# A change to a kernel

A Trainium2 kernel in Tile. Each change is traced through the code before it is run; then its result is given, and at the end why.

## The inputs

The reference program's inputs, by name, type and shape:

~~~text
x: float32 [32, 128, 512]
cond_1024: float32 [32, 512]
itok_BxS_2_50255: int32 [32, 128]
L0_cond_router_w: float32 [8, 512]
L0_cond_router_t_w: float32 [8, 512]
L0_cond_router_bias: float32 [8]
L0_cond_sw1: float32 [1024, 512]
L0_cond_sw3: float32 [1024, 512]
L0_cond_sw2: float32 [512, 1024]
L0_cond_rw1: float32 [8, 256, 512]
L0_cond_rw2: float32 [8, 512, 256]
L0_ffn_Wp1: float32 [512, 128]
L0_ffn_bp1: float32 [128]
L0_ffn_Wp2: float32 [128, 8]
L0_ffn_bp2: float32 [8]
L0_ffn_W1: float32 [8, 512, 1024]
L0_ffn_b1: float32 [8, 1024]
L0_ffn_W2: float32 [8, 1024, 512]
L0_ffn_b2: float32 [8, 512]
L0_ffn_Wo: float32 [512, 512]
L0_ffn_bo: float32 [512]
L1_cond_time_maa_k: float32 [512]
L1_cond_time_maa_r: float32 [512]
L1_cond_w_recept: float32 [512, 512]
L1_cond_w_key: float32 [16, 512, 1024]
L1_cond_w_value: float32 [16, 1024, 512]
L1_ffn_wf: float32 [512, 512]
L1_ffn_uf: float32 [512, 512]
L1_ffn_bf: float32 [512]
L1_ffn_wi: float32 [512, 512]
L1_ffn_ui: float32 [512, 512]
L1_ffn_bi: float32 [512]
L1_ffn_wc: float32 [512, 512]
L1_ffn_uc: float32 [512, 512]
L1_ffn_bc: float32 [512]
L1_ffn_wo: float32 [512, 512]
L1_ffn_uo: float32 [512, 512]
L1_ffn_bo: float32 [512]
L1_ffn_in_c: float32 [512]
~~~

## The kernel

This version passes the check below. Parts that the changes do not touch are left out, as marked.

~~~python
from contextlib import ExitStack, contextmanager, nullcontext
import concourse.bass as bass
import concourse.tile as tile
from concourse import mybir
from concourse._compat import with_exitstack
from concourse.masks import make_identity, make_upper_triangular
F32 = mybir.dt.float32
I32 = mybir.dt.int32
U32 = mybir.dt.uint32
FR = mybir.dt.float32r
BF = mybir.dt.bfloat16
F16 = mybir.dt.float16
# ... lines 13 to 15 left out
PSUM = bass.MemoryType.PSUM
DRAM = bass.MemoryType.DRAM
P = 128
D = 512
KD = D // P
NB = 32
N = NB * P
GB = 4
NG = NB // GB
GT = GB * P
# ... lines 26 to 30 left out
KF = F1 // P
HR = 256
# ... lines 33 to 42 left out
def tile_kernel(ctx: ExitStack, tc: tile.TileContext, a: dict, out: bass.AP):
    nc = tc.nc
    def mm(ps, lhsT, rhs, start, stop):
        nc.tensor.matmul(ps, lhsT=lhsT, rhs=rhs, start=start, stop=stop)
    def shifted(pool, n, by=SHIFT, **kw):
        return pool.tile([P, n + (LINE if by == SHIFT else by)], FR, **kw)[:, by : by + n]
    def split(hi, lo, src):
        first = nc.scalar.copy(hi, src).ins
        done = nc.vector.tensor_tensor(lo, src, hi.bitcast(F32), ALU.subtract).ins
        last_split[:] = first, done
        return done
    last_split, last_product, later = [], [], []
    def queue_behind(ins, other):
        tc.add_manual_dep(
            ins, other.name,
            mybir.DependencyInfo(mybir.DependencyClass.NoSync, mybir.DependencyReason.DATA),
            reason="issue_after",
        )
    def hold_back():
        while later:
            queue_behind(later.pop(), last_product[0])
    @contextmanager
    def behind(both):
        with tc.issue_after(both[0]), tc.issue_after(both[1]):
            yield
    def mm3(ps, left, right, kd, start=True, stop=True):
        last = 3 * kd - 1
        for k in range(kd):
            for n, (hl, hr) in enumerate(((0, 0), (0, 1), (1, 0))):
                done = nc.tensor.matmul(
# ... lines 73 to 77 left out
    dram = ctx.enter_context(tc.tile_pool(name="dram", bufs=1, space=DRAM))
# ... lines 79 to 84 left out
    xk_d = dram.tile([N, D], F32, tag="xk", name="xk_d")
    sh_d = dram.tile([(NG // 2 + 1) * GT, D], F32, tag="sh", name="sh_d")
    o_d = dram.tile([NBLK * P, D], F32, tag="o", name="o_d")
    res_d = dram.tile([NSLOT + P, D], F32, tag="res", name="res_d")
    const = ctx.enter_context(tc.tile_pool(name="const", bufs=1))
    ident = const.tile([P, P], F32, name="ident")
# ... lines 91 to 131 left out
    with ExitStack() as sa:
# ... lines 133 to 143 left out
        KEPT = KF * (NG // 2)
        sw_raw, sw_hl, x_raw, xhl = {}, {}, {}, {}
        act_split = []
# ... lines 147 to 152 left out
        def split_sw(n, which=range(3)):
            if n >= KEPT:
                c = n % KF
                if n < KEPT + KF:
                    if c % 2 == 0:
                        kept_u[c // 2] = wh.tile([P, 2, 2, 2, KD, P], FR, tag="w", name=f"kept_u{c}")
                    if c % 4 == 0:
                        kept_d[c // 4] = dn_p.tile([P, 4, 2, D], FR, tag="d", name=f"kept_d{c}")
                sw_hl[n] = kept_u[c // 2][:, c % 2], kept_d[c // 4][:, c % 4]
            if n < KEPT + KF:
                if n not in sw_hl:
                    up = swu.tile([P, 2, 2, KD, P], FR, tag="u", name=f"swu_{n}")
                    sw_hl[n] = up, swd.tile([P, 2, D], FR, tag="d", name=f"swd_{n}")
                up, dn = sw_hl[n]
                for w in which:
                    raw = sw_raw[n].pop(w)
                    if w < 2:
                        split(up[:, 0, w], up[:, 1, w], raw.rearrange("p (k f) -> p k f", k=KD))
                    else:
                        split(dn[:, 0], dn[:, 1], raw)
# ... lines 173 to 178 left out
        def split_x(g):
            if g < NG:
                xhl[g] = []
                for k, raw in enumerate(x_raw.pop(g)):
                    t = xh.tile([P, 2, GT], FR, tag="x", name=f"xhl_{g}_{k}")
                    split(t[:, 0], t[:, 1], raw)
                    xhl[g].append(t)
        def shared(groups, pools, hook, done, mid=None, before_last=None, more=False):
            tp, ps_acc, ps_mm = pools
            acts, accs = {}, {}
            def up(n):
# ... lines 190 to 192 left out
                for w in range(2):
                    ps.append(ps_mm.tile([P, GT], F32, tag="mm", name=f"p{w}_{n}"))
# ... lines 195 to 217 left out
            first, last = groups[0] * KF, (groups[-1] + 1) * KF - 1
# ... lines 219 to 236 left out
        with ExitStack() as s0:
# ... lines 238 to 245 left out
            def turn_x(i, pool, tag, bufs=2):
                if i < NBLK:
                    x = xg.pop(i)
                    pt = ps_x.tile([P, KD, P], F32, tag="t", name=f"ptx_{i}")
# ... lines 250 to 262 left out
            rt = srt.enter_context(tc.tile_pool(name="rt", bufs=1, side="right", **kw))
# ... lines 264 to 271 left out
            ps_mm = s_mm.enter_context(tc.tile_pool(name="ps_mm0", bufs=3, space=PSUM, side="right", **kw))
# ... lines 273 to 295 left out
            ones = rtile([P, P], "ones")
            nc.gpsimd.memset(ones, 1.0)
# ... lines 298 to 308 left out
            nc.vector.tensor_scalar(down, iota_q[:, :E0], -1.0, float(E0), ALU.mult, ALU.add)
            rwa = rtile([P, KD, 2 * E0], "rwa", FR)
            rwb = rtile([P, KD, 2 * E0], "rwb", FR)
            nc.vector.memset(rwb.bitcast(F32), 0.0)
            nc.vector.tensor_copy(rwb[:, :, :E0], rw)
            nc.vector.tensor_copy(rwa[:, :, :E0], rw)
            nc.vector.tensor_tensor(rwa[:, :, E0:], rw, rwa[:, :, :E0].bitcast(F32), ALU.subtract)
            zt = rtile([2 * E0, NG, GT], "zt")
            def seq_bias():
                sum_ = None
                for k in range(KD):
                    pr = rtile([P, NB, E0], f"pr_{k}")
                    nc.vector.tensor_tensor(
                        pr,
                        condT[:, k, :].unsqueeze(2).to_broadcast([P, NB, E0]),
                        rtw[:, k, :].unsqueeze(1).to_broadcast([P, NB, E0]),
                        ALU.mult,
                    )
                    if k > 0:
                        nc.vector.tensor_tensor(pr, pr, sum_, ALU.add)
                    sum_ = pr
# ... lines 330 to 336 stand in the diff
                    xrs[i] = rt.tile([P, GT], F32, tag="xrr", bufs=6, name=f"xr_{g}_{k}")
                    with tc.issue_after(first_loads):
                        nc.sync.dma_start(out=xrs[i], in_=a["x"][g][:, k, :])
            def router(i):
                g, k = divmod(i, KD)
                if g == 0:
                    xk = xhl[0][k]
                else:
                    xk = rt.tile([P, 2, GT], FR, tag="xr", bufs=2, name=f"xrhl_{g}_{k}")
# ... lines 346 to 355 stand in the diff
                    g, j = divmod(b, GB)
                    nc.tensor.transpose(ps[:, b, :], zt[:, g, bass.ts(j, P)], ident[: 2 * E0, : 2 * E0])
                nc.vector.tensor_tensor(z, ps[:, :, :E0], tbias, ALU.add)
                nc.vector.tensor_tensor(z, z, ps[:, :, E0:], ALU.add)
            def places(flags, n, pre):
                ps = ps_r.tile([P, NB, n], F32, tag="r", name=f"{pre}_all")
                mm(ps, ones_h, flags, True, True)
# ... lines 363 to 375 left out
                mm(ps, upper_h, flags, True, True)
# ... lines 377 to 379 left out
            def parts(v, pre, shape):
# ... lines 381 to 388 left out
                nc.vector.tensor_scalar(hi, hi, 1.0 / P, None, ALU.mult)
                return hi, lo
            def invert(out, his, los, nblk, pre):
# ... lines 392 to 394 left out
                for m, (hi, lo, b) in enumerate(pairs):
# ... lines 396 to 398 left out
                    nc.vector.tensor_scalar(
                        oi, iota_h[:, :nblk], hi, token[:, b : b + 1], ALU.is_equal, ALU.mult
                    )
                    mm(ps, oq, oi, m == 0, m == len(pairs) - 1)
# ... lines 403 to 436 left out
                before = rtile([P, E0, E0], "before")
# ... lines 438 to 486 left out
            def slots():
                e_i = rtile([P, NB], "e_i", I32)
                nc.vector.tensor_scalar(e_i, tok, E1 - 1, None, ALU.bitwise_and)
                nc.vector.tensor_scalar(e_i, e_i, 5099 % E1, None, ALU.mult)
# ... lines 491 to 502 left out
                nc.vector.tensor_tensor(at, at, oh, ALU.mult)
# ... lines 504 to 508 left out
                nc.vector.scalar_tensor_tensor(d, e_f, float(CAP), pos1, ALU.mult, ALU.add)
                nc.vector.tensor_scalar(d, d, -1.0 - NSLOT, None, ALU.add)
                nc.vector.tensor_tensor(d, d, keep, ALU.mult)
# ... lines 512 to 520 left out
            def store(g, accs):
                for j in range(GB):
                    ends = g == NG // 2 - 1
                    pool, tag, bufs = (raw_p, "raw", 6) if ends else (tp, "sh", 2)
                    sh = pool.tile([P, D], F32, tag=tag, bufs=bufs, name=f"sh_{g}_{j}")
                    nc.scalar.copy(sh, accs[j])
                    b = g * GB + j
                    (nc.sync if ends else nc.scalar).dma_start(out=sh_d[b * P : (b + 1) * P, :], in_=sh)
            steps = []
            NR = NG * KD
            def cut(m):
                return min(NR, KD + (NR - KD) * (m - 3) // 13) if m > 2 else 0
# ... lines 533 to 538 stand in the diff
                        fetch_r(i)
# ... lines 540 to 545 stand in the diff
                    return
                if g == 1 and c % 2 == 0 and c < 6:
                    kind = list(BIAS)[c // 2]
                    with tc.issue_after(last_load[0]):
                        nc.sync.dma_start(out=bias_d[:, bass.ts(BIAS[kind], KD)], in_=a[kind][:, KD * D :])
# ... lines 551 to 562 left out
                m, total = (g - 2) * KF + c - 5, 2 * KF - 6
                for n in range(2 * E0 * m // total, min(2 * E0 * (m + 1) // total, 2 * E0)):
                    e, w = divmod(n, 2)
                    for h in range(2):
                        s = bass.ts(2 * e + h, D)
                        raw = fetch(a[("rw1", "rw2")[w]][:, s], f"rraw_{n}_{h}")
                        split(r12[w][:, 0, s], r12[w][:, 1, s], raw)
                if g == 3 and c == KF - 2:
                    for i in range(3):
                        take(i)
            split_sw(0, (0,))
            split_x(0)
            split_sw(0, (1, 2))
            steps += [slots(), choose()]
            def first_turns():
                nonlocal ps_x, ps_u
                s_mm.close()
                R = dict(space=PSUM, side="right", **kw)
                ps_x = s1.enter_context(tc.tile_pool(name="ps_x", bufs=2, **R))
                ps_u = s1.enter_context(tc.tile_pool(name="ps_u", bufs=2, **R))
# ... lines 583 to 594 stand in the diff
            def know(i, *behind):
                with ExitStack() as order:
                    for ins in behind:
                        order.enter_context(tc.issue_after(ins))
                    cols[i] = first_col(i)
            def r_up(i):
                x, e = xb.pop(i), cols.pop(i)
                pu = ps_u.tile([P, HR], F32, tag="u", name=f"pur_{i}")
                last_pe[:] = [
# ... lines 604 to 610 stand in the diff
                pt = ps_h.tile([P, HR // P, P], F32, tag="t", name=f"pth_{i}")
                for k in range(HR // P):
                    last_pe[:] = [nc.tensor.transpose(pt[:, k, :], u[:, bass.ts(k, P)], ident).ins]
                h = bx.tile([P, 2, HR // P, P], FR, tag="hb" if i < NFULL else "hbm", name=f"hbr_{i}")
                split(h[:, 0], h[:, 1], pt)
                hb[i] = (h, e)
            def r_down(i):
                h, e = hb.pop(i)
                po = ps_o.tile([P, D], F32, tag="o", name=f"por_{i}")
                last_pe[:] = [
# ... lines 621 to 627 stand in the diff
            def maybe(n):
                last_pe.clear()
                with tc.If(used > pairs[n][0]):
                    for i in pairs[n]:
                        know(i, *last_pe)
# ... lines 633 to 640 left out
                last_pe.clear()
            know(0)
            for i in range(NFULL + 1):
# ... lines 644 to 652 left out
                if i < NFULL:
                    with behind(loads[1:3]) if i == FIRST - 3 else nullcontext():
                        turn_h(i)
                if i + 1 < NFULL:
                    know(i + 1, *last_pe, *(loads[:1] if i == FIRST - 3 else ()))
                if i == FIRST - 4:
                    engines = (nc.tensor, nc.scalar, nc.vector, nc.sync)
                    with tc.issue_after(last_pe[0]), behind(last_split):
# ... lines 661 to 674 left out
                if step == 0 and 0 <= n < len(pairs) - 1:
                    maybe(n)
                if i == NFULL - 16:
# ... lines 678 to 684 stand in the diff
        srw.close()
        wh = sw_.enter_context(tc.tile_pool(name="wh", bufs=4, side="right", **kw))
        wg = sw_.enter_context(tc.tile_pool(name="wg", bufs=3, side="right", **kw))
        wbc = sw_.enter_context(tc.tile_pool(name="wbc", bufs=4, side="right", **kw))
        po_p = sw_.enter_context(tc.tile_pool(name="po_p", bufs=1, side="right", **kw))
# ... lines 690 to 692 left out
        ones = po_p.tile([P, P], F32, name="ones2")
        nc.gpsimd.memset(ones, 1.0)
# ... lines 695 to 698 left out
        os_, shs = {}, {}
        def get_o(b, cp, bufs):
            o = []
            for n, idx in enumerate((s0_i, s1_i)):
                o.append(cp.tile([P, D], F32, tag=f"o{n}", bufs=bufs, name=f"o{n}_{b}"))
# ... lines 704 to 707 left out
            if b < NG // 2 * GB or b >= NB - GB:
                r = b if b < NG // 2 * GB else b - NB + GB + NG // 2 * GB
                shs[b] = cp.tile([P, D], F32, tag="sh", bufs=2 * bufs if bufs > 1 else 1, name=f"shc_{b}")
                nc.sync.dma_start(out=shs[b], in_=sh_d[r * P : (r + 1) * P, :])
            o.append(cp.tile([P, KD, P], F32, tag="xc", bufs=bufs, name=f"xc_{b}"))
# ... lines 713 to 725 stand in the diff
            nc.scalar.dma_start(out=hid_d[part][i], in_=o1)
            nc.gpsimd.tensor_copy(hl[:, :, b], hid[:, :, P - 1])
            for k in range(KD):
                nc.vector.scalar_tensor_tensor(
                    x[:, k, :], hid[:, k, :], bo3[:, k : k + 1], x[:, k, :], ALU.add, ALU.add
                )
            nc.sync.dma_start(out=xh_d[part][i], in_=x.rearrange("p k q -> p (k q)"))
        def where(b):
            return divmod(b, PARTS[0])
        def policy(b0, b1, sm, ps_t, room=None):
# ... lines 736 to 739 left out
            pp = ps_t.tile([P, nb], F32, tag="t", name=f"pol_{b0}")
            for k in range(KD):
                mm(pp, wp1[:, k, :], hl[:, k, b0:b1], k == 0, k == KD - 1)
            gl = stile([P, nb], "gl")
            nc.scalar.activation(gl, pp, AF.Gelu, bias=bp1)
            pr = stile(three, "pr")
            nc.vector.tensor_tensor(
# ... lines 747 to 753 stand in the diff
            nc.vector.tensor_reduce(mx, lg, AX.X, ALU.max)
            nc.vector.tensor_tensor(lg, lg, mx.unsqueeze(2).to_broadcast(three), ALU.subtract)
            ex = stile(three, "ex")
# ... lines 757 to 761 left out
            nc.vector.tensor_tensor(ex, ex, rs.unsqueeze(2).to_broadcast(three), ALU.mult)
# ... lines 763 to 768 left out
            nc.vector.tensor_tensor(is_m, is_m, neg.unsqueeze(1).to_broadcast(three), ALU.mult)
            row = stile([P, nb], "row")
            nc.vector.tensor_reduce(row, is_m, AX.X, ALU.min)
            nc.vector.tensor_scalar(row, row, float(E0), float(P), ALU.add, ALU.mult)
# ... lines 773 to 778 left out
            sel, tmp = (room[:, bass.ts(i, nb * nb)].rearrange("p (a b) -> p a b", b=nb) for i in range(2))
# ... lines 780 to 787 left out
            def by_place(out, v):
                nc.vector.tensor_tensor(tmp, sel, v.unsqueeze(1).to_broadcast(all2), ALU.mult)
# ... lines 790 to 796 left out
            nc.vector.tensor_scalar(new_i[:, b0:b1], same, -1.0, 1.0, ALU.mult, ALU.add)
            nc.vector.scalar_tensor_tensor(srow, same, float(SKIP), srow, ALU.mult, ALU.add)
# ... lines 799 to 807 left out
        def by_position(pool, i):
            n = D // NB
            for s in (bass.ts(i, n),):
                room = pool.tile([P, D], F32, tag="o0", name="room_slot").rearrange("p (i b) -> p i b", b=NB)
# ... lines 812 to 815 left out
                nc.vector.tensor_tensor(room, room, moved.unsqueeze(1).to_broadcast([P, n, NB]), ALU.mult)
# ... lines 817 to 820 left out
        for b in range(-1, NB):
            for kind, i in (("W1a", b + 1), ("W2a", b), ("W1b", b + 1), ("W2b", b)):
                if 0 <= i < NB:
                    order.append((kind, i))
# ... lines 825 to 828 left out
        def fetch_w(i):
            if i < len(todo):
# ... lines 831 to 837 left out
                last_w[:] = [got.ins]
# ... lines 839 to 846 left out
        def split_w(i):
            if i < len(todo):
                raw = raws.pop(i)
# ... lines 850 to 858 left out
                with tc.If(changed[b] != 0) if b in changed else nullcontext():
                    for q in range(2):
                        s = bass.ts(q, KD * D // 2)
                        split(flat[:, 0, s], flat[:, 1, s], raw[:, s])
# ... lines 863 to 869 stand in the diff
            cp = s2.enter_context(tc.tile_pool(name="cp", bufs=2, **kw))
            sm = s2.enter_context(tc.tile_pool(name="sm", bufs=1, **kw))
            ps_acc = s2.enter_context(tc.tile_pool(name="ps_acc2", bufs=4, space=PSUM, **kw))
            ps_mm = s2.enter_context(tc.tile_pool(name="ps_mm2", bufs=3, space=PSUM, **kw))
            ps_t = s2.enter_context(tc.tile_pool(name="ps_t2", bufs=1, space=PSUM, **kw))
            pools = (tp, ps_acc, ps_mm)
            h, last = NG // 2, NG - 1
            rest, flat, when = list(range(h * GB)), [], {}
            for g in range(h, NG):
                own = list(range((g - 1) * GB, g * GB)) if g > h else []
                for c in range(KF):
                    n = (2 if 0 < c < 3 else 0) if g == last else 1
                    n += (h < g < last and c == KF - 1) + (g == last - 1 and c == 3)
                    n -= g == h and c < 3
                    when[g, c] = []
                    for _ in range(n):
                        when[g, c].append((own if own and c > 0 else rest).pop(0))
                    flat += when[g, c]
            def sums(g, c):
                if when.get((g, c)):
                    b = when[g, c].pop(0)
                    combine(b, ps_t)
                    n = flat.index(b) + 2
                    if n < len(flat):
                        get_o(flat[n], cp, 3)
# ... lines 895 to 900 stand in the diff
                    if c == 0:
                        policy(0, PARTS[0], sm, ps_t)
                        for n in range(AHEAD):
                            fetch_w(n)
                    if 4 <= c < 4 + AHEAD:
                        with behind(act_split):
                            split_w(c - 4)
            def keep(g, accs):
                for j in range(GB):
                    b = g * GB + j
                    shs[b] = cp.tile([P, D], F32, tag="sh", bufs=6, name=f"shc_{b}")
# ... lines 912 to 918 stand in the diff
    sf, sd = ctx.enter_context(ExitStack()), ctx.enter_context(ExitStack())
    with ExitStack() as sb:
        kw = dict(reuse_waits="tile")
        lp = sb.enter_context(tc.tile_pool(name="lp", bufs=2, **kw))
        bp = sb.enter_context(tc.tile_pool(name="bp", bufs=1, **kw))
# ... lines 924 to 929 left out
        ps_u = sb.enter_context(tc.tile_pool(name="ps_uB", bufs=2, space=PSUM, **kw))
        ps_o = sb.enter_context(tc.tile_pool(name="ps_oB", bufs=1, space=PSUM, **kw))
        ps_t = sb.enter_context(tc.tile_pool(name="ps_tB", bufs=2, space=PSUM, **kw))
        ps_b = sb.enter_context(tc.tile_pool(name="ps_bB", bufs=3, space=PSUM, **kw))
        PB = 2
        HF = F1 // 2
        raw_b = {}
        def fetch_b(name):
            given = a[name].rearrange("p k n -> p (k n)")
            raw_b[name] = []
            for q, tag in enumerate(("dx", "xk")):
                raw = bp.tile([P, KD * D // 2], F32, tag=tag, name=f"raw_{name}{q}")
                nc.sync.dma_start(out=raw, in_=given[:, bass.ts(q, KD * D // 2)])
                raw_b[name].append(raw)
        def weight_b(name):
            pair = wb.tile([P, 2, KD, D], FR, tag=name, name=f"{name}_hl")
            flat = pair.rearrange("p h k n -> p h (k n)")
            for q, raw in enumerate(raw_b.pop(name)):
                s = bass.ts(q, KD * D // 2)
# ... lines 949 to 959 left out
        rTs, xks, xrs = {}, {}, {}
        def fetch_hid(b):
            if b < NB:
                hid_raw[b] = lp.tile([P, KD, P], F32, tag="hid", name=f"hidB_{b}")
                last_hid[:] = [
                    nc.sync.dma_start(out=hid_raw[b].rearrange("p k q -> p (k q)"), in_=by_seq(hid_d, b)).ins
# ... lines 966 to 980 left out
        def up(b, half):
            w = ws["W1" + half]
            pu = ps_u.tile([P, HF], F32, tag="u", name=f"pu_{b}{half}")
# ... lines 984 to 986 left out
        def bend(b, half):
            ue = ues.pop((b, half))
            pt = ps_t.tile([P, KD, P], F32, tag="t", name=f"pt_{b}{half}")
            for f in range(KD):
                done = nc.tensor.transpose(pt[:, f, :], ue[:, bass.ts(f, P)], ident)
# ... lines 992 to 1008 left out
        def turn_r(b):
            c, j = divmod(b, PB)
            ps = pss.pop(b)
            pt = ps_t.tile([P, KD, P], F32, tag="t", name=f"pr_{b}")
# ... lines 1013 to 1022 left out
        def close(c, last=False):
# ... lines 1024 to 1029 left out
            xk = bp.tile([P, KD, PB, P], F32, tag="xk", name=f"xk_{c}")
            def mix_k(k0, k1):
                s = slice(k0, k1)
                nc.vector.tensor_tensor(dx[:, s], x1[:, s, :, :P], x1[:, s, :, 1:], ALU.subtract)
                for k in range(k0, k1):
                    done = nc.vector.scalar_tensor_tensor(
# ... lines 1036 to 1038 left out
            for o2 in range(KD // 2):
                pb = ps_b.tile([P, 2, PB * P], F32, tag="b", name=f"pb_{c}_{o2}")
                for i in range(2):
                    o = 2 * o2 + i
                    done = mm3(
# ... lines 1044 to 1066 left out
        def mix_r(c, pool, tag):
# ... lines 1068 to 1072 left out
            if pool is not end_p:
                xrs[c] = pool.tile([P, 2, KD, PB, P], FR, tag=tag, name=f"xr_{c}")
            else:
                xr = shifted(pool, 2 * KD * PB * P, LINE - SHIFT, tag=tag, name=f"xr_{c}")
                xrs[c] = xr.rearrange("p (h k b q) -> p h k b q", h=2, k=KD, b=PB)
            split(xrs[c][:, 0], xrs[c][:, 1], dx)
        def send_k(b, queue=nc.sync):
            c, j = divmod(b, PB)
            pt = ps_t.tile([P, KD, P], F32, tag="t", name=f"ptB_{b}")
            for k in range(KD):
                nc.tensor.transpose(pt[:, k, :], xks[c][0][:, k, j, :], ident)
            rows = rp.tile([P, D], F32, tag="rows", bufs=2, name=f"rows_{b}")
            nc.scalar.copy(rows, pt.rearrange("p k q -> p (k q)"))
            return queue.dma_start(out=rows_of(xk_d, b), in_=rows).ins
        def send_v(b):
            c, j = divmod(b, PB)
            pv = ps_b.tile([P, D], F32, tag="b", name=f"pv_{b}")
            mm3(pv, lambda h, k: xrs[c][:, h, k, j, :], lambda h, k: wrec[:, h, k, :], KD)
            tag = "rows" if b < NB - 6 else ("ue", "hf")[b % 2]
            r = rp.tile([P, D], F32, tag=tag, bufs=2, name=f"r_{b}")
            nc.scalar.copy(r, pv)
            with tc.issue_after(last_piece[0]) if last_piece else nullcontext():
                stored[b] = nc.sync.dma_start(out=rows_of(v_d, b), in_=r).ins
# ... lines 1096 to 1103 left out
        for b in range(-1, NB + 1):
# ... lines 1105 to 1110 left out
            late, step = divmod(b - 3, 3)
            if 0 <= late < GB and step == 0:
                with tc.issue_after(last_hid[0]), tc.issue_after(last_w[0]):
                    get_o(NB - GB + late, cb, 1)
            gated = b - 4 if b % 2 == 0 and 0 <= b - 4 < NB - 6 else None
            if gated is not None:
                send_v(gated)
            if 0 <= b - 1 < NB:
# ... lines 1119 to 1124 stand in the diff
            if b == -1:
                fetch_xh(0)
            if b + 1 < NB:
                bend(b + 1, "a")
            if b in (1, 2):
                with behind(last_split):
# ... lines 1131 to 1134 left out
            if j == 0 and 0 < c < NB // PB:
                with behind(last_split) if b + 1 < NB else nullcontext():
# ... lines 1137 to 1143 left out
            if late == GB + 1 and step == 0:
# ... lines 1145 to 1151 left out
                down(b, "b")
                used()
            if b + 1 < NB:
# ... lines 1155 to 1161 stand in the diff
                        by_position(cb, step - 1)
            if j == PB - 1 and 0 <= c < NB // PB:
                wo_done, k_done = close(c, b == NB)
                fetch_xh(c + 1)
        with tc.issue_after(wo_done):
# ... lines 1167 to 1177 left out
        def fetch_piece(p):
            if p < NPC:
# ... lines 1180 to 1182 left out
                last_piece[:] = [got.ins]
        def split_piece(p):
            if p < NPC:
                raw = raws.pop(p)
# ... lines 1187 to 1203 left out
        for p in range(2):
            with behind(r_done):
                split_piece(p)
        with tc.issue_after(k_done), tc.issue_after(rows_done):
# ... lines 1208 to 1226 left out
    with sd:
# ... lines 1228 to 1232 left out
        tq = sd.enter_context(tc.tile_pool(name="tq", bufs=3, **R))
        ps_h = sd.enter_context(tc.tile_pool(name="ps_hD", bufs=3, space=PSUM, **kw))
        ps_t = sd.enter_context(tc.tile_pool(name="ps_tD", bufs=2, space=PSUM, **kw))
        ps_o = sd.enter_context(tc.tile_pool(name="ps_oD", bufs=3, space=PSUM, **kw))
        def turn_rows(e):
            if e < E1:
# ... lines 1239 to 1241 left out
                for s in range(NS):
                    pt = ps_t.tile([P, KD, P], F32, tag="t", name=f"ptD_{e}_{s}")
                    for k in range(KD):
                        turned = nc.tensor.transpose(pt[:, k, :], xe[:, s, bass.ts(k, P)], ident)
# ... lines 1246 to 1248 left out
        def use_piece(p):
# ... lines 1250 to 1267 left out
            else:
# ... lines 1269 to 1276 left out
                if i == 7:
                    for s in range(NS):
                        ob = tq.tile([P, D], F32, tag="ob", name=f"ob_{e}_{s}")
# ... lines 1280 to 1282 left out
        turned = turn_rows(0)
# ... lines 1284 to 1289 left out
        for p in range(NPC):
# ... lines 1291 to 1296 left out
            if p == NPC - 12:
# ... lines 1298 to 1301 left out
                pt = ps_t.tile([P, KD, P], F32, tag="t", name="ptC_0")
# ... lines 1303 to 1305 left out
            if p == NPC - 9:
# ... lines 1307 to 1309 left out
                def weight(name, pool, stage, bufs, tag="raw", parts=2, queue=nc.sync, pair=None):
# ... lines 1311 to 1314 left out
                    for h in range(parts):
                        raw = stage.tile([P, w], F32, tag=tag, bufs=bufs, name=f"raw_{name}{h}")
                        s = bass.ts(h, w)
                        got = queue.dma_start(out=raw, in_=flat[:, s])
                        if queue is nc.sync:
                            last_r[:] = [got.ins]
                        done = split(pair[:, 0, s], pair[:, 1, s], raw)
                        first_part[name] = first_part.get(name, done)
# ... lines 1323 to 1325 left out
    with sf:
# ... lines 1327 to 1332 left out
        yp = sf.enter_context(tc.tile_pool(name="yp", bufs=2, **kw))
# ... lines 1334 to 1336 left out
        ps_c = sf.enter_context(tc.tile_pool(name="ps_cF", bufs=1, space=PSUM, **kw))
# ... lines 1338 to 1340 left out
        def get_y(b):
# ... lines 1342 to 1348 left out
            with tc.issue_after(last_r[0]):
                at = nc.sync.value_load(pos_i[0:1, b : b + 1], min_val=0, max_val=PARTS[part] - 1)
            last_r[:] = [nc.sync.dma_start(out=r, in_=v_d[bass.ds((at + part * PARTS[0]) * P, P), :]).ins]
            ys[b] = (y, r)
            return got.ins
# ... lines 1354 to 1357 left out
        zA, zS, zts = {}, {}, {}
        def gate_y(b):
            n, j = divmod(b, 2)
# ... lines 1361 to 1367 stand in the diff
                zS[n] = z[:, KD * D :].rearrange("p (s h k q) -> p s h k q", s=4, h=2, k=K2)
# ... lines 1369 to 1375 stand in the diff
            nc.scalar.copy(zt, pt)
            g, i = divmod(b, GB)
            nc.sync.dma_start(out=z_d[g][i], in_=zt)
            if b >= LEAD:
                split(zA[n][:, j, 0], zA[n][:, j, 1], zt)
        def sums_z(n):
            zt = zts[n]
            a1, a2 = zt[:, 0, :K2], zt[:, 0, K2:]
            b1, b2 = zt[:, 1, :K2], zt[:, 1, K2:]
# ... lines 1385 to 1391 left out
        def turn(c, t):
            pt = ps_c.tile([P, KD, P], F32, tag="t", name=f"ptC_{t}")
            for k in range(KD):
                nc.tensor.transpose(pt[:, k, :], c[:, bass.ts(k, P)], ident)
            cT = gp.tile([P, 2, KD, P], FR, tag="cT", name=f"cT_{t}")
            split(cT[:, 0], cT[:, 1], pt)
# ... lines 1398 to 1400 left out
        def block(which, w, n):
# ... lines 1402 to 1407 left out
            mm3(ps, lambda h, k: left[:, h, k, :], lambda h, k: wt[w][:, h, bass.ts(k, D)], K2)
            return ps
        def plain(t, ps, which, start, stop):
# ... lines 1411 to 1418 left out
            for m, (half, w) in enumerate(todo):
                z = zA[n][:, j, :, half * K2 : (half + 1) * K2]
                done = mm3(
# ... lines 1422 to 1425 left out
        half_done, made = {}, []
# ... lines 1427 to 1452 left out
        def gate(t, n, ps, v, more):
# ... lines 1454 to 1456 left out
            if n == "i":
                nc.vector.tensor_tensor(v["i"], v["i"], v["c"], ALU.mult)
        def new_c(t, v, c):
            nc.vector.tensor_tensor(v["f"], v["f"], c, ALU.mult)
            new = gp.tile([P, D], F32, tag="c", bufs=2, name=f"c_{t + 1}")
            made[:] = [nc.vector.tensor_tensor(new, v["f"], v["i"], ALU.add).ins]
# ... lines 1463 to 1467 left out
        def raw_part(name, h, queue=nc.sync):
            raw = zop.tile([P, K2 * D], F32, tag="raw", name=f"raw_{name}{h}")
            got = queue.dma_start(out=raw, in_=a[name].rearrange("p k n -> p (k n)")[:, bass.ts(h, K2 * D)])
            if queue is nc.sync:
                last_r[:] = [got.ins]
# ... lines 1473 to 1479 left out
        for ob in last_ob:
            queue_behind(ob, last_split[0])
        i0, i1 = (raw_part("wi", h) for h in range(2))
        with tc.issue_after(both):
# ... lines 1484 to 1491 left out
        f01 = zp.tile([P, 2 * KD * D], F32, tag="z", name="raw_wf")
        f01 = [f01[:, bass.ts(h, K2 * D)] for h in range(2)]
        with tc.issue_after(first_got):
# ... lines 1495 to 1504 stand in the diff
        def rest_of_weights():
            nc.vector.tensor_tensor(i1, i1, i0, ALU.subtract)
            split_part("T2", i1)
            nc.vector.tensor_tensor(c1, c1, i1, ALU.subtract)
            nc.vector.tensor_tensor(c0, i1, c0, ALU.subtract)
            split_part("T3", c0)
            split_part("T4", c1)
        cT_next = cT
        for t in range(NB):
            cT = cT_next
            v = {}
            more = {**bias, **parts.pop(t, {})}
# ... lines 1517 to 1522 stand in the diff
                    gate(t, n, ps, v, more[n])
            else:
                for n in "cif":
# ... lines 1526 to 1534 stand in the diff
            n, odd = divmod(t + 1, 2)
            if t == 0:
# ... lines 1537 to 1542 stand in the diff
                    second_i(n)
                    plain(t + 1, ps, "f", True, False)
                else:
# ... lines 1546 to 1553 left out
            for b in (2, 3) if t == 0 else (t + 3,) if t + 3 < NB else ():
                gate_y(b)
# ... lines 1556 to 1559 left out
            if t == NB - 4:
                wo1 = zp.tile([P, 2, KD, D], FR, tag="z", name="wo_hl")
                for k in range(KD):
                    raw = yp.tile([P, D], F32, tag="yr"[k % 2], name=f"raw_wo{k}")
                    with tc.issue_after(last_r[0]):
                        nc.sync.dma_start(out=raw, in_=a["wo"][:, k, :])
                    split(wo1[:, 0, k], wo1[:, 1, k], raw)
                first_z = []
                for j in range(GB):
                    first_z.append(yp.tile([P, KD, P], F32, tag="yr"[j % 2], name=f"zr_0_{j}"))
                    nc.sync.dma_start(out=first_z[j], in_=z_d[0][j])
# ... lines 1571 to 1573 left out
        def fetch_z(g):
            if g < NG:
                zr[g] = op.tile([P, GB, KD, P], F32, tag="zr", bufs=2, name=f"zr_{g}")
# ... lines 1577 to 1579 left out
        def fetch_x1(g):
            if g < NG:
                x1s[g] = op.tile([P, GB, KD, P], F32, tag="x1", bufs=2, name=f"x1F_{g}")
                nc.sync.dma_start(
                    out=x1s[g].rearrange("p b k q -> p b (k q)"),
                    in_=x1_d[g * GB : (g + 1) * GB].rearrange("b p k q -> p b (k q)"),
                )
        homes = [(zp, "z"), (op, "zf"), (uci, "uc"), (uci, "ui"), (uf_p, "uf"), (op, "zf"), (uci, "uc"), (uci, "ui")]
        def split_z(g):
            pool, tag = homes[g]
            zs[g] = pool.tile([P, 2, KD, GT], FR, tag=tag, name=f"zF_{g}")
            if g == 0:
                for j, raw in enumerate(first_z):
                    s = bass.ts(j, P)
                    split(zs[g][:, 0, :, s], zs[g][:, 1, :, s], raw)
                return
            raw = zr.pop(g)
# ... lines 1597 to 1599 left out
        def unit(g, o):
            pool, tag = ((ps_g, "g"), (ps_b, "b"))[(g * KD + o) % 2]
            pos[g, o] = po = pool.tile([P, GT], F32, tag=tag, name=f"poF_{g}_{o}")
            mm3(po, lambda h, k: wo1[:, h, k, bass.ts(o, P)], lambda h, k: zs[g][:, h, k, :], KD)
        split_z(0)
        uo1 = op.tile([P, 2, KD * D], FR, tag="uo", name="uo_hl")
        for h in range(2):
            s = bass.ts(h, K2 * D)
            split(uo1[:, 0, s], uo1[:, 1, s], raw_part("uo", h))
        uo1 = uo1.rearrange("p h (k n) -> p h k n", k=KD)
        for g in (1, 2):
            fetch_z(g)
# ... lines 1612 to 1618 stand in the diff
            pool = ps_c if o % 2 else ps_y
            pc = pool.tile([P, P], F32, tag="t", name=f"cu_{o}")
            mm3(pc, lambda h, k: uo1[:, h, k, bass.ts(o, P)], lambda h, k: cT[:, h, k, :], KD)
            nc.scalar.activation(cu[:, o, :], pc, AF.Identity, bias=bo1[:, o : o + 1])
        def result(g, o):
            n, last = g * KD + o, (g, o) == (NG - 1, KD - 1)
            h = yp.tile([P, GB, P], F32, tag="yr"[n % 2], name=f"hF_{g}_{o}")
            po = pos.pop((g, o))
            nc.vector.tensor_tensor(
                h, po.rearrange("p (b t) -> p b t", t=P), cu[:, o, :].unsqueeze(1).to_broadcast([P, GB, P]), ALU.add
            )
            nc.scalar.activation(h, h, AF.Tanh)
            add = nc.gpsimd if n % 2 and not last else nc.vector
            add.tensor_tensor(h, h, x1s[g][:, :, o, :], ALU.add)
            nc.sync.dma_start(out=out[g][:, o, :], in_=h.rearrange("p b t -> p (b t)"))
        for g in range(NG):
            if g + 1 < NG:
# ... lines 1636 to 1642 left out
def kernel(**inputs):
# ... lines 1644 to 1662 left out
    given = {
        "x": i["x"].reshape(NG, GT, KD, P).transpose(0, 3, 2, 1),
# ... lines 1665 to 1717 left out
~~~

## The check

Each version is built for the chip and then run in the instruction-level simulator with its race detector on. The run must end, and the outputs must be finite and agree with the reference within bounds. A version can fail by a data race, a semaphore race, a deadlock, NaN or inf, wrong values, a read of memory that it has not written, or a refusal by the build. The simulator fills memory that was never written with NaN and refuses most reads of bytes that still belong to an earlier tile. Tile gives a tile its slot at its first write; tiles of one tag take their slots in the order in which the code first writes them, while other ready work may be reordered; a deadlock over slots is found when the kernel is built. The race detector takes semaphore waits and drains, with what follows from them, as order. Queue order serves between TensorE's matmuls and transposes, except in the row-tile case below; on another engine it does not order a compute instruction's write after an earlier compute instruction's read, whatever the distance. It also counts as data races, when nothing orders them, two engines on one PSUM bank and 32-partition quadrant, reads included; two matmuls from different row tiles of one tiling mode into one bank and quadrant; and two Pool instructions in which different Q7 cores both read or both write the same 16 partitions, the cores being counted from each operand's start partition. A wait on an engine's compute instruction covers its earlier compute instructions. Most reads of SBUF or PSUM bytes last written under another tensor's name are refused, padding included.

## Change 1, to the kernel above

~~~diff
--- before.py
+++ after.py
@@ -330,7 +330,7 @@
                 ps = ps_r.tile([P, NB, E0], F32, tag="r", name="ps_tb")
                 mm(ps, ones, sum_, True, True)
                 nc.vector.tensor_copy(tbias, ps)
-            xrs, rps = {}, {}
+            xrs, rps, first_zt = {}, {}, []
             def fetch_r(i):
                 g, k = divmod(i, KD)
                 if 0 < g < NG:
@@ -346,10 +346,17 @@
                     split(xk[:, 0], xk[:, 1], xrs.pop(i))
                 if k == 0:
                     rps[g] = ps_r.tile([2 * E0, GT], F32, tag="r", name=f"rt_{g}")
-                mm(rps[g], rwa[:, k, :], xk[:, 0, :], k == 0, False)
-                mm(rps[g], rwb[:, k, :], xk[:, 1, :], False, k == KD - 1)
+                for h, w in enumerate((rwa, rwb)):
+                    done = nc.tensor.matmul(
+                        rps[g], lhsT=w[:, k, :], rhs=xk[:, h, :],
+                        start=k + h == 0, stop=(k, h) == (KD - 1, 1),
+                    )
+                    if g == 0:
+                        later.append(done.ins)
                 if k == KD - 1:
-                    nc.scalar.copy(zt[:, g, :], rps.pop(g))
+                    z_out = nc.scalar.copy(zt[:, g, :], rps.pop(g)).ins
+                    if g == 0:
+                        first_zt[:] = [z_out]
             def scores():
                 ps = ps_r.tile([P, NB, 2 * E0], F32, tag="r", name="ps_z")
                 for b in range(NB):
@@ -533,6 +540,8 @@
             def mid0(n, w):
                 if n < KF:
                     m = 2 * n + w
+                    if m == 3:
+                        hold_back()
                     for i in range(cut(m), cut(m + 1)):
                         router(i)
                     for i in range(cut(m + 2), cut(m + 3)):
@@ -540,6 +549,8 @@
             r12 = []
             def hook2(g, c):
                 if g == 0:
+                    if c == 1:
+                        queue_behind(act_split[0], first_zt[0])
                     next(steps[0], None)
                     if c == KF - 1:
                         seq_bias()
@@ -583,12 +594,13 @@
                 turn_x(0, tp, "act")
             shared(range(NG // 2), pools, hook2, store, mid0, first_turns)
             r1, r2 = r12
+        last_obr = []
         with s1:
             bx = s1.enter_context(tc.tile_pool(name="bx", bufs=2, **kw))
             ps_o = s1.enter_context(tc.tile_pool(name="ps_o", bufs=2, space=PSUM, **kw))
             ps_h = s1.enter_context(tc.tile_pool(name="ps_h", bufs=2, space=PSUM, **kw))
             us, hb = {}, {}
-            last_pe = []
+            last_pe, last_ge = [], []
             def first_col(i):
                 return nc.tensor.value_load(blk_e[0:1, i : i + 1], min_val=0, max_val=(E0 - 1) * RCOL)
             cols = {}
@@ -604,7 +616,7 @@
                     mm3(pu, lambda h, k: x[:, h, k, :], lambda h, k: r1[:, h, bass.ds(e + k * HR, HR)], KD)
                 ]
                 u = bx.tile([P, HR], F32, tag="ge", name=f"ge_{i}")
-                nc.scalar.activation(u, pu, AF.Gelu)
+                last_ge[:] = [nc.scalar.activation(u, pu, AF.Gelu).ins]
                 us[i] = (u, e)
             def turn_h(i):
                 u, e = us.pop(i)
@@ -621,7 +633,7 @@
                     mm3(po, lambda q, k: h[:, q, k, :], lambda q, k: r2[:, q, bass.ds(e + k * D, D)], HR // P)
                 ]
                 ob = bx.tile([P, D], F32, tag="ob", name=f"obr_{i}")
-                nc.vector.tensor_copy(ob, po)
+                last_obr[:] = [nc.vector.tensor_copy(ob, po).ins]
                 return nc.sync.dma_start(out=o_d[i * P : (i + 1) * P, :], in_=ob).ins
             pairs = [range(i, min(i + 2, NBLK)) for i in range(NFULL, NBLK, 2)] + [range(0)]
             FIRST, STEP = 16, 6
@@ -678,7 +690,8 @@
                     with tc.issue_after(stored):
                         fetch_x(NG // 2)
                 if i == NFULL - 10:
-                    split_x(NG // 2)
+                    with tc.issue_after(last_ge[0]):
+                        split_x(NG // 2)
                     fetch_sw(KEPT)
                     fetch_sw(KEPT + 1)
         sxg.close()
@@ -713,13 +726,15 @@
             g, j = divmod(b, GB)
             nc.sync.dma_start(out=o[-1], in_=a["x"][g][:, :, bass.ts(j, P)])
             os_[b] = o
-        def combine(b, ps_t):
+        def combine(b, ps_t, held=False):
             o0, o1, x = os_.pop(b)
             nc.vector.scalar_tensor_tensor(o0, o0, g0[:, b : b + 1], shs.pop(b), ALU.mult, ALU.add)
             nc.vector.scalar_tensor_tensor(o0, o1, g1[:, b : b + 1], o0, ALU.mult, ALU.add)
             pt = ps_t.tile([P, KD, P], F32, tag="t", name=f"pth_{b}")
             for k in range(KD):
-                nc.tensor.transpose(pt[:, k, :], o0[:, bass.ts(k, P)], ident)
+                turned = nc.tensor.transpose(pt[:, k, :], o0[:, bass.ts(k, P)], ident)
+                if held:
+                    later.append(turned.ins)
             hid = o1.rearrange("p (k q) -> p k q", k=KD)
             nc.scalar.activation(hid, pt, AF.Copy, scale=1.0 / 3.0)
             part, i = where(b)
@@ -747,7 +762,7 @@
                 pr, gl.unsqueeze(2).to_broadcast(three), wp2.unsqueeze(1).to_broadcast(three), ALU.mult
             )
             pl = ps_t.tile(three, F32, tag="t", name=f"pl_{b0}")
-            mm(pl, ones, pr, True, True)
+            later.append(nc.tensor.matmul(pl, lhsT=ones, rhs=pr, start=True, stop=True).ins)
             lg = stile(three, "lg")
             nc.vector.tensor_tensor(lg, pl, bp2.unsqueeze(1).to_broadcast(three), ALU.add)
             mx = stile([P, nb], "mx")
@@ -863,7 +878,9 @@
                 fetch_w(i + AHEAD)
         with ExitStack() as s2:
             dn_p = s2.enter_context(tc.tile_pool(name="dn_p", bufs=2, side="right", **kw))
-            split_sw(KEPT)
+            split_sw(KEPT, (0,))
+            queue_behind(last_obr[0], last_split[1])
+            split_sw(KEPT, (1, 2))
             pad2 = dn_p.tile([P, 320 // 4], F32, bufs=1, name="pad2")
             nc.gpsimd.memset(pad2, 0.0)
             tp = s2.enter_context(tc.tile_pool(name="tp2", bufs=2, **kw))
@@ -895,6 +912,8 @@
             def between(n, w):
                 if w == 0:
                     sums(*divmod(n - 1, KF))
+                elif n == last * KF + 1:
+                    hold_back()
             def hook2(g, c):
                 sums(g, c)
                 if g == last:
@@ -912,7 +931,7 @@
                     nc.scalar.copy(shs[b], accs[j])
                     if g == last:
                         i = h * GB + j
-                        nc.scalar.dma_start(out=sh_d[i * P : (i + 1) * P, :], in_=shs[b])
+                        nc.sync.dma_start(out=sh_d[i * P : (i + 1) * P, :], in_=shs[b])
             get_o(flat[0], cp, 3)
             get_o(flat[1], cp, 3)
             shared(range(h, NG), pools, hook2, keep, between)
@@ -1119,6 +1138,7 @@
                 r_done = turn_r(b - 1)
             if 0 <= b < NB:
                 down(b, "a")
+                hold_back()
                 used()
             if gated is not None:
                 send_v(gated + 1)
@@ -1155,7 +1175,7 @@
                 bend(b + 1, "b")
                 with behind(last_split), tc.issue_after(last_turn[0]):
                     if 0 <= late < GB and step == 2:
-                        combine(NB - GB + late, ps_t)
+                        combine(NB - GB + late, ps_t, True)
                     if late == GB and step == 0:
                         policy(PARTS[0], NB, cb, ps_t)
                     if late == GB and step > 0:
@@ -1361,7 +1381,8 @@
             y, r = ys.pop(b)
             if b >= LEAD:
                 nc.scalar.activation(r, r, AF.Sigmoid)
-            nc.vector.tensor_tensor(r, y, r, ALU.mult)
+            with tc.issue_after(last_split[1]) if b == 1 else nullcontext():
+                nc.vector.tensor_tensor(r, y, r, ALU.mult)
             if j == 0:
                 z = zp.tile([P, 2 * KD * D], FR, tag="z", name=f"z_{n}")
                 zA[n] = z[:, : KD * D].rearrange("p (j h k q) -> p j h k q", j=2, h=2, k=KD)
@@ -1369,7 +1390,9 @@
                 zts[n] = first_p.tile([P, 2, KD, P], F32, tag="cT0", name=f"zt_{n}")
             pt = (ps_c if b == 1 else ps_y).tile([P, KD, P], F32, tag="t", name=f"ptF_{b}")
             for k in range(KD):
-                nc.tensor.transpose(pt[:, k, :], r[:, bass.ts(k, P)], ident)
+                turned = nc.tensor.transpose(pt[:, k, :], r[:, bass.ts(k, P)], ident)
+                if b == 1:
+                    later.append(turned.ins)
             zt = zts[n][:, j]
             if b < LEAD:
                 split(zA[n][:, j, 0], zA[n][:, j, 1], pt)
@@ -1495,10 +1518,11 @@
             for h in range(2):
                 nc.gpsimd.dma_start(out=f01[h], in_=a["wf"].rearrange("p k n -> p (k n)")[:, bass.ts(h, K2 * D)])
         gate_y(0)
-        with behind(last_split):
+        first_z = tuple(last_split)
+        gate_y(1)
+        with behind(first_z):
             for h in range(2):
                 split_part(f"f{h}", f01[h])
-        gate_y(1)
         for b in range(LEAD):
             get_y(b + LEAD)
         bias = {n: load_row("b" + n, D, keep_p) for n in "cif"}
@@ -1517,6 +1541,7 @@
             if t == 0:
                 for n in "ci":
                     done = plain(0, ps, n, False, True)
+                    hold_back()
                 with tc.issue_after(done):
                     plain(0, ps, "f", False, True)
                 for n in "cif":
@@ -1526,9 +1551,6 @@
                     from_c(t, n, ps, cT, n not in ps, True)
                     gate(t, n, ps, v, more[n])
             c = new_c(t, v, c)
-            if t == 0:
-                with tc.issue_after(made[0]):
-                    rest_of_weights()
             ps = {}
             if t == 1:
                 nc.vector.tensor_tensor(bias["i"], bias["i"], bias["c"], ALU.subtract)
@@ -1537,6 +1559,8 @@
                 for w in "ci":
                     plain(1, ps, w, True, False)
                 cT_next = turn(c, t + 1)
+                with behind(last_split):
+                    rest_of_weights()
                 plain(1, ps, "f", True, False)
             elif t < NB - 1:
                 if odd:
@@ -1612,7 +1636,7 @@
         for g in range(2):
             fetch_x1(g)
         cT = cT_next
-        for o in range(2):
+        for o in range(KD):
             unit(0, o)
         cu = gp.tile([P, KD, P], F32, tag="vc", name="cu")
         for o in range(KD):
~~~

### Trace

1. The hunks, in order.
 - `router`: two `mm` calls become a loop over `rwa`/`rwb`. Group 0's matmuls go to `later`; the `zt` copy is kept in `first_zt`. PSUM tag "r".
 - `mid0`: `hold_back()` at m == 3. `hook2`: `act_split[0]` is put behind `first_zt[0]`.
 - `last_obr`, `last_ge`: handles of the `ob` copy and the Gelu.
 - `split_x(NG // 2)` goes behind `last_ge[0]`.
 - `combine` gets `held`; its transposes may go to `later`. `policy` appends its `pl` matmul.
 - `split_sw(KEPT)` becomes two calls, with `last_obr[0]` put behind the split between them. Tags "w" and "d".
 - `between`: `hold_back()` at n == last * KF + 1, w != 0.
 - `keep`: the `sh_d` store moves from the scalar queue to the sync queue.
 - Phase B: `hold_back()` after `down(b, "a")`; `combine(..., True)`.
 - `gate_y`: block 1's multiply goes behind `last_split[1]`; its transposes go to `later`. `gate_y(1)` moves before the `f` splits.
 - Step t == 0: `hold_back()` after each `plain(0, ...)` for "c" and "i". `rest_of_weights()` moves to t == 1's preparation.
 - End: four units of group 0 are issued instead of two.

2. Router arithmetic. With KD = 4 the loop runs (k, h) = (0,0), (0,1), (1,0), ..., (3,1). `start=k + h == 0` holds only at (0,0) and `stop` only at (3,1). Weights are `rwa` with `xk[:, 0]` and `rwb` with `xk[:, 1]`, as before. One `first_mm` opens the bank, as the Trainium skill's PSUM page asks of a group. The accumulation is unchanged.

3. Can the first `hold_back` miss or tie a knot? `cut(2)` = 0 and `cut(3)` = 4 + 0 = 4, so m = 2 runs routers 0 to 3: eight matmuls in `later`, and `first_zt` is set. At m = 3 they go behind `last_product[0]`. The up products take x and sw operands, none of which come from the router. The copy into `zt` then precedes an activation split. Where `last_product` and `act_split` are set is in lines left out; the printed lines show no cycle.

4. `split_sw` in two calls: does it still fill one tile? The call at the start, `split_sw(0, (0,))` then `split_sw(0, (1, 2))`, goes through `if n not in sw_hl:`. For n = 0 < KEPT the second call finds the entry and writes the same tile.

5. The new calls have n = KEPT = KF * (NG // 2) = 4 * KF, so `if n >= KEPT:` is taken and c = n % KF = 0. In the first call `n < KEPT + KF` holds and `c % 2 == 0` holds, so `kept_u[0] = wh.tile(...)` makes a tile, A. `c % 4 == 0` makes a `kept_d[0]`. Then `sw_hl[n] = kept_u[c // 2][:, c % 2], kept_d[c // 4][:, c % 4]` names them. With `which` = (0,), `split(up[:, 0, w], up[:, 1, w], ...)` writes A[:, 0, :, 0], and `sw_raw[n].pop(0)` consumes the raw tile.

6. In the second call the same tests hold again, and no `if n not in sw_hl` stands over them. `kept_u[0] = wh.tile(...)` makes a second tile, B; `kept_d[0]` is made again; `sw_hl[KEPT]` is overwritten to point at B. With `which` = (1, 2) the call writes B[:, 0, :, 1] and all of `dn`. `if n not in sw_hl` further down is false, because the entry has just been set.

7. Does anything else write B[:, 0, :, 0]? Raw part 0 of n = KEPT is already popped. The next n, KEPT + 1, has c = 1: it makes no new tile and writes B[:, 1]. For n >= KEPT + KF the `c` of 0 only rebinds `sw_hl[n]` to `kept_u[0]` and writes nothing, since `if n < KEPT + KF:` fails. So no printed line writes w = 0 of chunk 0 in B, neither hi nor lo.

8. Who reads it? `shared(range(h, NG), ...)` starts at group h = 4, so its first up chunk is `groups[0] * KF` = KEPT. `up(n)` makes `p0` and `p1` for w in range(2). Its matmul lines are left out, but the w = 0 half of `sw_hl[n]` is the stationary data split for `p0`. It must come from B, as A is reachable through no name after the second call. The same chunk is read again in groups 5, 6 and 7.

9. What lies there? `wh` opens right after `srw.close()`, on the right side. B's slot is obtained at its first write, the w = 1 split. Its w = 0 columns therefore hold bytes of earlier tiles or never-written fill. Either way the read is of bytes not written under B's name.

10. Does the extra tile itself stall the build? Tag "w" has four slots. A has writes and no reader, so it is released after its split and its slot is free for a later tile. The first `kept_d` is never written, so it never takes a slot. No cycle follows from these.

11. `queue_behind(last_obr[0], last_split[1])` puts the last `ob` copy after A's subtract. A's bytes may wait for tiles in `srw`; the `ob` copy reads PSUM `po` and writes `bx`. No printed dependence makes A's split wait for that copy. Some `r_down` calls may sit in `tc.If` blocks in left-out lines, so this stays unconfirmed.

12. `between` and `policy`: `pl` is appended in `hook2(last, 0)` and released into order by `hold_back` in the up of chunk last * KF + 1. This needs that hook to be traced before that up; the driving loop (lines 219 to 236) is left out, so it remains a possible hazard only.

13. Phase B: `combine(..., True)` runs at b = 5, 8, 11, 14 and its transposes go behind `down(b + 1, "a")`. That product needs `bend(b + 1, "a")`, traced earlier in the same iteration, and the single `ps_oB` slot. A transpose cannot read PSUM, so the product must be copied out before `turn_r` uses tag "t". No cycle shows.

14. `keep` on the sync queue: DRAM tile `sh_d` is tracked by the tile framework, so the later loads wait. Four units over two tags: slot waits fall on units alone, while the `cu` products use tag "t". The following loop is left out.

15. `rest_of_weights` moves from t = 0 to t = 1's preparation, before the step that first shows use of later weights; its readers are in left-out lines. `first_z = tuple(last_split)` freezes block 0's split for `behind`. These change only order.

16. Weighing: steps 5 to 9 hold on every schedule, at the first up chunk of group 4. The possible ordering cycle of step 12 is not established. The forecast is a refused read of bytes that the second `kept_u0` tile has never written.

Verdict before the run: it reads memory that it has not written, or goes out of bounds (chance of passing: 4 in 100).

### Result

The version read memory that it had not written, or went out of bounds.

~~~text
RuntimeError: Attempt to read data for sbuf tensor kept_u0_7119 (id: 1061) accessed memory that's potentially conflicting with
  - r1_2493 (line 572, id: 565)
~~~

## Trying a fix

Steps 5 to 9 found this fault: `kept_u0_7119` is the second tile, and the conflicting `r1_2493` is the earlier owner of its unwritten bytes. The repair must keep one tile pair across both calls; guarding the allocation in `split_sw` preserves the split order.

~~~diff
--- before.py
+++ after.py
@@ -154,5 +154,5 @@
             if n >= KEPT:
                 c = n % KF
-                if n < KEPT + KF:
+                if n < KEPT + KF and n not in sw_hl:
                     if c % 2 == 0:
                         kept_u[c // 2] = wh.tile([P, 2, 2, 2, KD, P], FR, tag="w", name=f"kept_u{c}")
~~~

The second call now finds `sw_hl[KEPT]` and makes neither tile, so parts 0, 1 and 2 land in the pair that the up chunk reads. Tag "w" takes one tile fewer. If a left-out line set `sw_hl[KEPT]` earlier, allocation would be skipped, which is unlikely. The held products of step 12 could still hide a fault, but the build already accepted their order. Chance of passing: 88 in 100.

The patched version passed the check.

The run confirms that guarding the allocation removes the refused read, and that the change then passes whole, with the `last_obr` edge and both partial calls kept; it was not run on a chip. The patch cures the fault, adds no order and gives up nothing. The same condition also covers `kept_d`.

## Why change 1 failed

The deciding rule, that most reads of SBUF or PSUM bytes last written under another tensor's name are refused, is the check's and the message's; the missing write is in the code. Before the change, the single call `split_sw(KEPT)` made the tiles and filled all three parts at once, so the unguarded creation did no harm.

By the code, a chip would be harmed too: the likely reader, the w = 0 product, would take leftover bytes, which the message ascribes to `r1`, for split weights. Not run.

The trace in hindsight. Steps 5 to 9 decided it, and they hold. The result settles step 9's choice: the bytes were an earlier tile's, not never-written fill.

Step 10's clause that A has no reader is false as written: the subtract in A's own `split` reads `hi.bitcast(F32)`, and the release after that split still holds.

Step 8 rests on left-out matmul lines. Steps 3, 11, 12, 14 and 15 left ordering open for the same reason. The patched version keeps all of those edits, step 11's edge among them, and runs to the end, so their doubts close as far as the check goes. No second fault showed.

To carry over. When one call to a tile-filling helper is split into several partial calls, check that a tile which the parts share is created only once, by a guard or otherwise, so that a later call does not rebind the name to a fresh tile and strand the part already written.
